# A change to a kernel

A Trainium2 kernel in raw Bass for eight cores. Each change is traced through the code before it is run; then its result is given, and at the end why.

## The inputs

From the reference program:

~~~python
kernel_name = 'mk_sandwich_d1_jaxref_1024_717a54'
~~~

The reference program's inputs, by name, type and shape, before any split over the cores:

~~~text
L0_attn_x: float32 [8, 4096, 1024]
L0_attn_norm1_w: float32 [1024]
L0_attn_norm1_b: float32 [1024]
L0_attn_gate_w: float32 [1024, 2048]
L0_attn_gate_b: float32 [2048]
L0_attn_state_w: float32 [1024, 1024]
L0_attn_state_b: float32 [1024]
L0_attn_out_w: float32 [1024, 1024]
L0_attn_out_b: float32 [1024]
L0_attn_norm2_w: float32 [1024]
L0_attn_norm2_b: float32 [1024]
L0_attn_mlp_w1: float32 [1024, 4096]
L0_attn_mlp_b1: float32 [4096]
L0_attn_mlp_w2: float32 [4096, 1024]
L0_attn_mlp_b2: float32 [1024]
L0_ffn_router_w: float32 [1024, 8]
L0_ffn_router_b: float32 [8]
L0_ffn_sw1: float32 [1024, 2048]
L0_ffn_sb1: float32 [2048]
L0_ffn_sw2: float32 [2048, 1024]
L0_ffn_sb2: float32 [1024]
L0_ffn_rw1: float32 [8, 1024, 2048]
L0_ffn_rb1: float32 [8, 2048]
L0_ffn_rw2: float32 [8, 2048, 1024]
L0_ffn_rb2: float32 [8, 1024]
~~~

## The kernel

This version passes the check below. Parts that the changes do not touch are left out, as marked.

~~~python
import numpy as np
from contextlib import ExitStack
import concourse.bass as bass
import concourse.mybir as mybir
from concourse.bass_utils import run_bass_kernel_spmd
F32 = mybir.dt.float32
BF16 = mybir.dt.bfloat16
I32 = mybir.dt.int32
AF = mybir.ActivationFunctionType
ALU = mybir.AluOpType
AX = mybir.AxisListType
D = 1024
DC = 8
TT = 512
TC = 4
HM = 4096
HF = 2048
NE = 8
# ... lines 19 to 24 stand in the diff
    man += [("mlp_w2", kq * 1024, fh * 512) for fh in range(2) for kq in range(4)]
    return man
def _ring_order(NT):
    order = [("out", 0, nh) for nh in range(2)]
    for t in range(NT):
        order += [("mlp1", t, q) for q in range(8)]
        if t + 1 < NT:
            order += [("out", t + 1, nh) for nh in range(2)]
        order += [("mlp2", t, i) for i in range(8)]
    return order
def build(S):
# ... lines 36 to 42 stand in the diff
    dy = nc.dram_tensor("y", [S, D], F32, kind="ExternalOutput")
    dw = {}
    for nm, shp in [
        ("gate_w", [D, 2 * D]), ("state_w", [D, D]), ("out_w", [D, D]),
        ("mlp_w1", [D, HM]), ("mlp_w2", [HM, D]),
        ("sw1", [D, HF]), ("sw2", [HF, D]), ("router_w", [D, NE]),
        ("rw1", [NE, D, HF]), ("rw2", [NE, HF, D]),
        ("state_b", [128, D]), ("out_b", [1, D]),
        ("mlp_b2", [1, D]), ("router_b", [1, NE]),
        ("sb2", [1, D]), ("rb2", [1, NE * D]),
        ("state_b_c", [128, 8]), ("gate_b_c", [128, 16]), ("mlp_b1_c", [128, 32]),
        ("sb1_c", [128, 16]), ("rb1_r", [NE * 128, 16]),
        ("n1w_c", [128, 8]), ("n1b_c", [128, 8]), ("n2w_c", [128, 8]), ("n2b_c", [128, 8]),
    ]:
        dw[nm] = nc.dram_tensor(nm, shp, F32, kind="ExternalInput")
    d_id = nc.dram_tensor("ident_f32", [128, 128], F32, kind="ExternalInput")
    d_bconst = nc.dram_tensor("bconst", [128, 512], BF16, kind="ExternalInput")
    d_slot0 = nc.dram_tensor("slot0", [NSL, 2], I32, kind="ExternalInput")
    d_pairs = nc.dram_tensor("pairs", [128, 4 * NCH], I32, kind="ExternalInput")
    d_iota = nc.dram_tensor("iotas", [128, 64], F32, kind="ExternalInput")
    man = _ring_pieces()
    ring = _ring_order(NT)
    RIDX = {k: g for g, k in enumerate(ring)}
    NPIECE = len(man)
    wcache = nc.dram_tensor("wcache", [NPIECE, 128, 4096], BF16, kind="Internal")
    ec1 = [nc.dram_tensor(f"ec1{h}", [NE * 128, 8192], BF16, kind="Internal") for h in "ab"]
    ec2 = [nc.dram_tensor(f"ec2{h}", [NE * 128, 8192], BF16, kind="Internal") for h in "ab"]
    sc1 = nc.dram_tensor("sc1", [128, 8 * HF], BF16, kind="Internal")
    sc2 = nc.dram_tensor("sc2", [128, 16 * D], BF16, kind="Internal")
    yd = nc.dram_tensor("yd", [NT, 128, 4096], BF16, kind="Internal")
    x1d = nc.dram_tensor("x1d", [S, D], F32, kind="Internal")
    xtd = nc.dram_tensor("xtd", [NT, 128, 4096], BF16, kind="Internal")
    xnd = nc.dram_tensor("xnd", [S, D], BF16, kind="Internal")
    sld = nc.dram_tensor("sld", [NSL, 2], I32, kind="Internal")
    ysd = nc.dram_tensor("ysd", [2 * S + NSL, D], F32, kind="Internal")
    ctx = ExitStack()
    sb = lambda n, s, d=F32: ctx.enter_context(nc.sbuf_tensor(n, s, d))
# ... lines 80 to 83 left out
    iotas = sb("iotas_s", [128, 64])
    IO_E, IO_E4, IO_P, IO_J = 0, 8, 16, 20
    rowsb = sb("rowsb", [1, 2048 + 16], BF16)
    rb2all = sb("rb2all", [NE + 1, 1024], BF16)
    w2kT = sb("w2kT", [NE + 1, S], BF16)
# ... lines 89 to 117 left out
    ridx = sb("ridx", [128, 2 * NCH], I32)
    wts = sb("wts", [128, 2 * NCH])
    cnt = sb("cnt", [128, 8])
    cnti = sb("cnti", [128, 8], I32)
# ... lines 122 to 131 stand in the diff
    pairs = sb("pairs_s", [128, 4 * NCH], I32)
    A0 = (nc.sbuf_base + 31) // 32 * 32
    K = 1024
    at = lambda n, off, s, d=F32: nc.alloc_sbuf_tensor_at(n, s, d, offset=A0 + off * K)
# ... lines 136 to 145 left out
    Bys = [at(f"Bys{i}", 152 + 8 * i, [128, 4096], BF16) for i in range(2)]
# ... lines 147 to 149 left out
    RS = [at(f"RS{i}", 8 * i if i < 4 else 112, [128, 4096], BF16) for i in range(NR)]
    H1 = [at("H1a", 32, [128, 8192], BF16), at("H1b", 136, [128, 8192], BF16)]
    M = [at("M0", 48, [128, 4096]), at("M1", 64, [128, 4096])]
    XB = at("XB", 96, [128, 4096])
    x2T = at("x2T", 120, [128, 4096], BF16)
# ... lines 155 to 162 stand in the diff
           [at("EW2ba", 80, [128, 8192], BF16), at("EW2bb", 96, [128, 8192], BF16)]]
    XG = [at(f"XG{i}", 128 + 2 * i, [128, D], BF16) for i in range(4)]
    OF = [at(f"OF{i}", 136 + 4 * i, [128, D]) for i in range(3)]
    RB = [at(f"RB{i}", 148 + i, [128, 16]) for i in range(2)]
    HE = [at(f"HE{i}", 152 + 8 * i, [128, 16 * GT], BF16) for i in range(2)]
    XT = [at(f"XT{i}", 168 + 4 * i, [128, 8 * GT], BF16) for i in range(2)]
    SW2 = at("SW2", 0, [128, 16 * D], BF16)
    SW1 = at("SW1", 48, [128, 8 * HF], BF16)
    HS = [at("HS0", 32, [128, 8192], BF16), at("HS1", 112, [128, 8192], BF16)]
    AC = [at(f"AC{i}", 80 + 4 * i, [128, D]) for i in range(4)]
    XR = [at(f"XR{i}", 96 + 4 * i, [128, D]) for i in range(3)]
    GA = [at(f"GA{i}", o, [128, D]) for i, o in enumerate((108, 128, 132, 136, 140, 144, 168, 172))]
    XL = [at("XL0", 160, [128, 4096], BF16), at("XL1", 152, [128, 4096], BF16)]
    h1 = lambda c, o0, o1: H1[c // 16][:, (c % 16) * 512 + o0:(c % 16) * 512 + o1]
# ... lines 177 to 190 stand in the diff
    sm = {n: ctx.enter_context(nc.semaphore(n)) for n in names}
# ... lines 192 to 199 stand in the diff
    on = lambda ap: bass.IndirectOffsetOnAxis(ap=ap, axis=0)
    kcn = lambda d, r0_, c0, n: d[r0_:r0_ + 1024, c0:c0 + n].rearrange("(c p) n -> p c n", p=128)
    PNO = {"out": 0, "mlp1": 2, "mlp2": 10}
    def piece_used(g):
        kind, t, i = ring[g]
        if kind == "out":
            return sm["p_out"], 8 * t + 4 * i + 4
        if kind == "mlp1":
            return sm["p_h1"], 32 * t + 4 * i + 4
# ... lines 209 to 215 stand in the diff
    convs += [(sc1.ap().rearrange("p (c n) -> p c n", n=HF)[:, :, h * 1024:(h + 1) * 1024],
               kcn(dw["sw1"].ap(), 0, h * 1024, 1024)) for h in range(2)]
    convs += [(sc2.ap().rearrange("p (c n) -> p c n", n=D)[:, h * 8:(h + 1) * 8, :],
               kcn(dw["sw2"].ap(), h * 1024, 0, 1024)) for h in range(2)]
    NCONV = len(convs)
    def sync_program(q):
        q.dma_start(fold(X0[0]), rows_t(dx, 0)).then_inc(c_x[0], 16)
        q.dma_start(ident[:, :], d_id.ap()).then_inc(sm["c_qb"], 16)
        for c0, name, n in cols:
            q.dma_start(colsb[:, c0:c0 + n], dw[name].ap()).then_inc(sm["c_qb"], 16)
# ... lines 226 to 241 stand in the diff
                q.wait_ge(sm["p_gate"], 16 * NT)
            elif g == NR - 1:
                q.wait_ge(sm["p_delta"], NT)
# ... lines 245 to 266 stand in the diff
                q.wait_ge(sm["p_sh"], 16 * (t - 1))
            q.dma_start(XL[t % 2][:, :], xtd.ap()[t]).then_inc(sm[f"c_xl{t % 2}"], 16)
        def load_rows(n):
            if n >= 4:
                q.wait_ge(sm["v_acc2"], 2 * (n - 4) + 2)
            for i in range(2):
                s = (2 * n + i) % 8
                q.dma_start(GA[s][:, :], ysd.ap()[i * S + n * 128:i * S + (n + 1) * 128, :]).then_inc(sm[f"c_ga{s}"], 16)
        def load_rest(n):
            if n >= 3:
# ... lines 277 to 282 stand in the diff
        q.wait_ge(sm["p_e1"], 16 * NG)
        q.dma_start(SW2[:, :], sc2.ap()).then_inc(sm["c_sw2"], 16)
        for n in range(3):
            load_rest(n)
        q.wait_ge(sm["p_e2"], 4 * NG)
        load_tile(1)
        for i in range(3):
            q.wait_ge(sm[f"c_of{i}"], 16 * (2 * NG // 3))
# ... lines 291 to 300 left out
                q.dma_start(chunk(dy, n), AC[tc][:, :]).then_inc(sm[f"c_y{tc}"], 16)
                if n + 3 < NCH:
                    load_rest(n + 3)
# ... lines 304 to 309 stand in the diff
            g.dma_start(gw3[:, :, i * 512:(i + 1) * 512],
                        kcn(dw["gate_w"].ap(), 0, i * 512, 512)).then_inc(sm[f"c_g{i}"], 16)
        for i in range(2):
            g.dma_start(st3[:, :, i * 512:(i + 1) * 512],
                        kcn(dw["state_w"].ap(), 0, i * 512, 512)).then_inc(sm[f"c_s{i}"], 16)
        g.wait_ge(sm["v_one"], 1)
        g.dma_start(rowsb[:, 0:1024], dw["out_b"].ap()).then_inc(sm["c_qgb"], 16)
        g.dma_start(rowsb[:, 1024:2048], dw["mlp_b2"].ap()).then_inc(sm["c_qgb"], 16)
        g.dma_start(rowsb[:, 2048:2048 + NE], dw["router_b"].ap()).then_inc(sm["c_qgb"], 16)
        g.dma_start(rb2all[0:NE, :],
                    dw["rb2"].ap()[0:1, :].rearrange("o (e f) -> (o e) f", f=D)).then_inc(sm["c_qgb"], 16)
        g.dma_start(rb2all[NE:NE + 1, :], dw["sb2"].ap()).then_inc(sm["c_qgb"], 16)
# ... lines 322 to 333 stand in the diff
                    src, k0, n0 = man[i]
# ... lines 335 to 371 stand in the diff
                for i in range(2):
                    k = i * NCH + n
# ... lines 374 to 392 stand in the diff
            for h in range(2):
                k = 2 * j + h
                g.indirect_dma_start(out=pt[:, 2 * k:2 * k + 2], out_offset=None, in_=sld.ap(),
                                     in_offset=on(oidx[:, h * NG + j:h * NG + j + 1])).then_inc(sm[f"c_pt{j % 3}"], 16)
        def load_x(j):
            par = j % 2
# ... lines 399 to 401 left out
            for h in range(2):
                k = 2 * j + h
                g.indirect_dma_start(out=XG[2 * par + h][:, :], out_offset=None, in_=xnd.ap(),
                                     in_offset=on(pt[:, 2 * k + 1:2 * k + 2])).then_inc(sm[f"c_xg{par}"], 16)
        def load_bias(j):
# ... lines 407 to 424 stand in the diff
                g.wait_ge(sm["v_of"], 2 * n + 2)
                g.indirect_dma_start(out=ysd.ap(), out_offset=on(pt[:, 4 * j + 2 * tc:4 * j + 2 * tc + 1]),
# ... lines 427 to 440 stand in the diff
            if j + 2 < NG:
                load_x(j + 2)
            if j >= 1:
                store_rows(j - 1)
            if j + 2 < NG:
                load_first(j + 2, 0)
                load_first(j + 2, 1)
# ... lines 448 to 453 stand in the diff
            g = RIDX[(kind, t, i)]
            pe.wait_ge(sm[f"c_r{g % NR}"], 16 * (g // NR + 1))
            return RS[g % NR]
        def tr1(t, fc):
            if fc >= 4:
                pe.wait_ge(sm["a_xnf"], 8 * t + fc - 4 + 1)
            elif t >= 1:
                pe.wait_ge(sm["a_gg"], 8 * (t - 1) + 4 + fc + 1)
            for tcj in range(TC):
                ins = pe.transpose(BK(fc % 4)[:, tcj * 128:(tcj + 1) * 128],
                                   Ftn[:, tcj * 1024 + fc * 128: tcj * 1024 + (fc + 1) * 128], ident[:, :])
            ins.then_inc(sm["p_tr1"], 1)
        def gate(t):
            pe.wait_ge(sm["v_xnb"], 8 * (t + 1))
            for half in range(2):
                for fo in range(8):
                    if t == 0 and fo % 4 == 0:
                        pe.wait_ge(sm[f"c_g{2 * half + fo // 4}"], 16)
                    if half == 1 and fo < 4:
                        pe.wait_ge(sm["v_xg"], 8 * t + 4 + fo + 1)
                    elif half == 0 and fo >= 4:
                        pe.wait_ge(sm["v_xg"], 8 * t + fo - 4 + 1)
                    elif half == 1:
                        pe.wait_ge(sm["a_gg"], 8 * t + fo - 4 + 1)
                    for kc in range(DC):
                        c0 = kc * 2048 + half * 1024 + fo * 128
                        ins = pe.matmul(BK(fo % 4), GW[:, c0:c0 + 128], Bxn[:, kc * 512:(kc + 1) * 512],
                                        start=(kc == 0), stop=(kc == DC - 1))
                    ins.then_inc(sm["p_gate"], 1)
        def delta(t):
# ... lines 484 to 487 left out
            for kc in range(DC):
                ins = pe.matmul(BK(7), wbar[:, kc * 128:(kc + 1) * 128], Bxn[:, kc * 512:(kc + 1) * 512],
                                start=(kc == 0), stop=(kc == DC - 1))
            ins.then_inc(sm["p_delta"], 1)
        def state(t, fo):
            if t == 0 and fo % 4 == 0:
                pe.wait_ge(sm[f"c_s{fo // 4}"], 16)
            if fo == 0:
                pe.wait_ge(sm["v_xg"], 8 * (t + 1))
                pe.wait_ge(sm["a_gg"], 8 * (t + 1))
            for which in range(2):
# ... lines 499 to 504 left out
                for kc in range(DC):
                    c0 = kc * 1024 + fo * 128
# ... lines 507 to 510 left out
        def out(t):
            pe.wait_ge(sm[f"c_yl{t % 2}"], 16 * (t // 2 + 1))
            for nh in range(2):
                ws = piece("out", t, nh)
                for tc in range(TC):
# ... lines 516 to 529 left out
                    pe.matmul(BK(2 + n % 2), ones_b, rowsb[0:1, nh * 512:(nh + 1) * 512],
                              start=False, stop=True).then_inc(sm["p_out"], 1)
        def tr2(t):
# ... lines 533 to 535 left out
            for fc in range(DC):
                if fc >= 3:
                    pe.wait_ge(sm["a_x2"], 8 * t + fc - 3 + 1)
# ... lines 539 to 542 left out
        def mlp1(t, q):
# ... lines 544 to 546 left out
            for fl in range(4):
                hc = 4 * q + fl
                if hc >= 2:
                    pe.wait_ge(sm["a_h1"], 32 * t + hc - 2 + 1)
# ... lines 551 to 553 left out
                ins.then_inc(sm["p_h1"], 1)
        def mlp2(t, fh):
            if fh == 0:
                pe.wait_ge(sm["a_h1"], 32 * (t + 1))
                if t >= 1:
                    pe.wait_ge(sm["v_fin"], 4 * t)
# ... lines 560 to 571 left out
        def tr3(t):
            pe.wait_ge(sm["v_tn4"], t + 1)
# ... lines 574 to 580 left out
        def router(t):
            pe.wait_ge(sm["v_fin"], 4 * (t + 1))
# ... lines 583 to 606 left out
        pe.wait_ge(sm["c_qb"], NQB)
        pe.wait_ge(sm["v_tn"], 1)
        for fc in range(DC):
            tr1(0, fc)
        for t in range(NT):
# ... lines 612 to 614 left out
            if more:
                pe.wait_ge(sm["v_tn"], t + 2)
                for fc in range(4):
                    tr1(t + 1, fc)
            for fo in range(8):
# ... lines 620 to 623 left out
                if not more and fo == 3:
                    pe.wait_ge(sm["c_qgb"], NQGB)
                    out(0)
        tr2(0)
        for t in range(NT):
# ... lines 629 to 633 left out
            mlp1(t, 6)
            if t >= 1:
                router(t - 1)
            mlp1(t, 7)
# ... lines 638 to 653 left out
    def tensor_experts(pe):
        def transposed(j):
            par = j % 2
            pe.wait_ge(sm[f"c_xg{par}"], 32 * (j // 2 + 1))
            if j >= 2:
                pe.wait_ge(sm["p_e1"], 16 * (j - 1))
            for q in range(2):
                if j >= 1:
                    pe.wait_ge(sm["a_he"], 16 * (j - 1) + 13 + q)
                for kk in range(4):
                    for h in range(2):
                        ins = pe.transpose(BKB(q)[:, kk * GT + h * 128:kk * GT + (h + 1) * 128],
                                           XG[2 * par + h][:, (4 * q + kk) * 128:(4 * q + kk + 1) * 128], identb)
                ins.then_inc(sm["p_xt"], 1)
        pe.wait_ge(sm["a_wt"], NT)
        transposed(0)
        for j in range(NG):
            par = j % 2
# ... lines 672 to 681 stand in the diff
                    pe.wait_ge(sm["a_he"], 16 * (j - 1) + 12 + hc + 1)
                w = EW1[par][hc // 8]
                for kc in range(DC):
                    o = kc * 1024 + (hc % 8) * 128
                    ins = pe.matmul(BK(hc % 4)[:, 0:GT], w[:, o:o + 128],
                                    XT[par][:, kc * GT:(kc + 1) * GT], start=(kc == 0), stop=(kc == DC - 1))
                ins.then_inc(sm["p_e1"], 1)
            if j + 1 < NG:
# ... lines 690 to 699 stand in the diff
                        pe.wait_ge(sm["v_of"], 4 * (j - 1) + n + 1)
                    for k in range(8):
                        kl = 8 * h + k
                        ins = pe.matmul(BK(4 + n), HE[par][:, kl * GT + tc * 128:kl * GT + (tc + 1) * 128],
                                        EW2[par][h][:, k * D + fh * 512:k * D + (fh + 1) * 512],
# ... lines 705 to 709 left out
    def tensor_shared(pe):
        def first(t):
            pe.wait_ge(sm[f"c_xl{t % 2}"], 16 * (t // 2 + 1))
            for hc in range(16):
                if 16 * t + hc >= 4:
                    pe.wait_ge(sm["a_sh"], 16 * t + hc - 4 + 1)
                for kc in range(DC):
                    ins = pe.matmul(BK(hc % 4), SW1[:, kc * HF + hc * 128:kc * HF + (hc + 1) * 128],
                                    XL[t % 2][:, kc * 512:(kc + 1) * 512], start=(kc == 0), stop=(kc == DC - 1))
                ins.then_inc(sm["p_sh"], 1)
        pe.wait_ge(sm["c_sw1"], 16)
        pe.wait_ge(sm["a_he"], 16 * NG)
        first(0)
        pe.wait_ge(sm["c_sw2"], 16)
        pe.wait_ge(sm["v_of"], 4 * NG)
        for t in range(NT):
            if t + 1 < NT:
                first(t + 1)
            pe.wait_ge(sm["a_sh"], 16 * (t + 1))
            for tc in range(TC):
                for fh in range(2):
# ... lines 731 to 734 left out
                    for kl in range(16):
                        pe.matmul(BK(bk), HS[t % 2][:, kl * 512 + tc * 128:kl * 512 + (tc + 1) * 128],
                                  SW2[:, kl * D + fh * 512:kl * D + (fh + 1) * 512], start=(kl == 0), stop=False)
                    pe.matmul(BK(bk), w2kT[:, t * TT + tc * 128:t * TT + (tc + 1) * 128],
                              rb2all[:, fh * 512:(fh + 1) * 512], start=False, stop=True).then_inc(sm["p_sw2"], 1)
    def scalar_program(s):
        def xnf(t, fc):
            s.wait_ge(sm["p_tr1"], 8 * t + fc + 1)
            s.activation(XNF[:, fc * 512:(fc + 1) * 512], BK(fc % 4), AF.Identity,
                         scale=colsb[:, CB_N1W + fc:CB_N1W + fc + 1],
                         bias=colsb[:, CB_N1B + fc:CB_N1B + fc + 1]).then_inc(sm["a_xnf"], 1)
        def to_x2(t):
            for fc in range(DC):
                s.wait_ge(sm["p_tr2"], 8 * t + fc + 1)
                s.activation(x2T[:, fc * 512:(fc + 1) * 512], BK(fc % 3), AF.Identity,
                             scale=colsb[:, CB_N2W + fc:CB_N2W + fc + 1],
                             bias=colsb[:, CB_N2B + fc:CB_N2B + fc + 1]).then_inc(sm["a_x2"], 1)
# ... lines 752 to 757 left out
        s.wait_ge(sm["c_qb"], NQB)
        s.wait_ge(sm["v_one"], 1)
        for fc in range(DC):
            xnf(0, fc)
        for t in range(NT):
# ... lines 763 to 773 left out
            else:
                s.wait_ge(sm["v_scan"], 8 * t)
# ... lines 776 to 780 left out
            if t + 1 < NT:
                s.wait_ge(sm["v_xg"], 8 * (t + 1))
# ... lines 783 to 785 left out
        for t in range(NT):
            for hc in range(32):
                if t == 0 and hc == 16:
                    s.wait_ge(sm["v_scan"], 8 * NT)
                s.wait_ge(sm["p_h1"], 32 * t + hc + 1)
                s.activation(h1(hc, 0, 512), BK(hc % 2), AF.Gelu,
                             bias=colsb[:, CB_MLP1 + hc:CB_MLP1 + hc + 1]).then_inc(sm["a_h1"], 1)
# ... lines 793 to 800 left out
        for j in range(NG):
            par = j % 2
            s.wait_ge(sm[f"c_rb{par}"], 16 * (j // 2 + 1))
            if j >= 2:
                s.wait_ge(sm["p_e2"], 4 * (j - 1))
            for hc in range(16):
                s.wait_ge(sm["p_e1"], 16 * j + hc + 1)
                s.activation(HE[par][:, hc * GT:(hc + 1) * GT], BK(hc % 4)[:, 0:GT], AF.Gelu,
                             bias=RB[par][:, hc:hc + 1]).then_inc(sm["a_he"], 1)
        for t in range(NT):
            for hc in range(16):
                s.wait_ge(sm["p_sh"], 16 * t + hc + 1)
                if hc == 0 and t < 2:
                    s.wait_ge(sm["p_e2"], 4 * NG)
                elif hc == 0:
                    s.wait_ge(sm["p_sw2"], 8 * (t - 1))
                s.activation(HS[t % 2][:, hc * 512:(hc + 1) * 512], BK(hc % 4), AF.Gelu,
                             bias=colsb[:, CB_SB1 + hc:CB_SB1 + hc + 1]).then_inc(sm["a_sh"], 1)
    def vector_program(v):
# ... lines 820 to 850 left out
        def stats0(t):
            c0, q0 = TC * t, 4 * (t % 2)
# ... lines 853 to 864 left out
        def normed0(t):
            if t >= 1:
                v.wait_ge(sm["p_tr1"], 8 * t)
            normed(Ftn, X0[t % 2], cols4(mean0, TC * t), cols4(r01, 4 * (t % 2))).then_inc(sm["v_tn"], 1)
        def to_bf16(t, fc):
            v.wait_ge(sm["a_xnf"], 8 * t + fc + 1)
            v.tensor_copy(Bxn[:, fc * 512:(fc + 1) * 512], XNF[:, fc * 512:(fc + 1) * 512]).then_inc(sm["v_xnb"], 1)
        def residual(t):
            v.wait_ge(sm[f"c_m{t % 2}"], 16 * (t // 2 + 1))
            normed(M[t % 2], M[t % 2], cols4(mean0, TC * t), cols4(r0, TC * t))
            v.drain()
        def after_out(t):
            m = M[t % 2]
            for n in range(8):
                nh, tc = n // 4, n % 4
                o = tc * 1024 + nh * 512
                v.wait_ge(sm["p_out"], 8 * t + n + 1)
                v.tensor_tensor(m[:, o:o + 512], BK(2 + n % 2), m[:, o:o + 512], ALU.add).then_inc(sm["v_mid"], 1)
# ... lines 883 to 892 left out
        def after_mlp(t, fh):
            m = M[t % 2]
            for tc in range(TC):
                o = tc * 1024 + fh * 512
                v.wait_ge(sm["p_mlp"], 8 * t + 4 * fh + tc + 1)
                v.tensor_tensor(m[:, o:o + 512], BK(4 + tc), m[:, o:o + 512], ALU.add).then_inc(sm["v_bout"], 1)
# ... lines 899 to 903 left out
        def leave(t):
            m = M[t % 2]
            aggregate(stx, mvx)
            newton(rr[:, :], mvx[:, 1:8:2], 4)
            normed(m, m, cols4(mvx, 0, 2), cols4(rr, 0))
            v.drain()
            v.wait_ge(sm["c_xb"], 16 * (t + 1))
            for tc in range(TC):
                ins = v.tensor_tensor(XB[:, tc * 1024:(tc + 1) * 1024], XB[:, tc * 1024:(tc + 1) * 1024],
                                      m[:, tc * 1024:(tc + 1) * 1024], ALU.add)
            ins.then_inc(sm["v_x1"], 1)
            v.drain()
            stats(XB, sta, mva)
            newton(rr[:, :], mva[:, 1:8:2], 4)
            if t >= 1:
                v.wait_ge(sm["c_xn"], 16 * t)
                v.wait_ge(sm["p_tr3"], 4 * t)
            normed(tn4, XB, cols4(mva, 0, 2), cols4(rr, 0)).then_inc(sm["v_tn4"], 1)
            if t >= 1:
                v.wait_ge(sm["c_xt"], 16 * t)
                v.wait_ge(sm["p_rt"], t)
            for i in range(4):
                v.wait_ge(sm["p_tr3"], 4 * t + i + 1)
                v.tensor_copy(xT[:, i * 1024:(i + 1) * 1024], BKB(4 + i)).then_inc(sm["v_fin"], 1)
            v.drain()
# ... lines 929 to 932 left out
        v.drain()
        v.engine_nop().then_inc(sm["v_one"], 1)
        stats0(0)
# ... lines 936 to 952 stand in the diff
                normed0(t + 1)
            for fo in range(8):
                v.wait_ge(sm["a_silu"], 8 * t + fo + 1)
                v.tensor_tensor(Bxg[:, fo * 512:(fo + 1) * 512], BK(fo % 4),
                                XNF[:, fo * 512:(fo + 1) * 512], ALU.mult).then_inc(sm["v_xg"], 1)
            if t == 0:
# ... lines 959 to 963 left out
                v.tensor_tensor(wbarf[:, 0:8], wbarf[:, 0:8], wbarf[:, 8:16], ALU.add)
                v.drain()
                v.tensor_scalar(wbarf[:, 0:8], wbarf[:, 0:8], 1.0 / D, None, ALU.mult)
                v.drain()
                v.tensor_copy(wbar[:, :].rearrange("p (c n) -> p c n", n=128),
                              wbarf[:, 0:8].unsqueeze(2).to_broadcast([128, 8, 128])).then_inc(sm["v_wbar"], 1)
# ... lines 970 to 973 left out
            for fo in range(8):
                if fo == 0:
                    v.wait_ge(sm["a_ds"], t + 1)
                    if t >= 2:
                        v.wait_ge(sm[f"c_ys{par}"], 16 * (t // 2))
# ... lines 979 to 982 left out
                v.scalar_tensor_tensor(UR[fo % 2][:, :], BK(4 + (2 * fo) % 4), bias, drep[:, :],
                                       ALU.add, ALU.mult).then_inc(sm["v_u"], 1)
                v.wait_ge(sm["p_state"], 16 * t + 2 * fo + 2)
                v.drain()
                v.scalar_tensor_tensor(DR[fo % 2][:, :], BK(4 + (2 * fo + 1) % 4), bias, UR[fo % 2][:, :],
                                       ALU.add, ALU.mult).then_inc(sm["v_dbu"], 1)
# ... lines 989 to 994 left out
                v.tensor_tensor_scan(Bys[par][:, fo * 512:(fo + 1) * 512], darep[:, :], DR[fo % 2][:, :], init,
                                     ALU.mult, ALU.add).then_inc(sm["v_scan"], 1)
# ... lines 997 to 1023 left out
    def vector_routing(v):
# ... lines 1025 to 1044 left out
        def routed(t):
# ... lines 1046 to 1052 left out
            v.tensor_tensor(g3(px), g3(px), per_c(smr, 8), ALU.mult)
            v.drain()
            first_of_max(px, w1c, tmp, oh1)
            v.scalar_tensor_tensor(px[:, :], oh1[:, :], -2.0, px[:, :], ALU.mult, ALU.add)
            v.drain()
            first_of_max(px, w2c, tmp, oh2)
            v.tensor_tensor(mb[:, :], oh1[:, :], oh2[:, :], ALU.add).then_inc(sm["v_mb"], 1)
            if t >= 1:
                v.wait_ge(sm["p_wt"], t)
            v.tensor_tensor(g3(w2k), g3(oh1), w1c.unsqueeze(2).to_broadcast([128, TC, NE]), ALU.mult)
            v.tensor_tensor(g3(tmp), g3(oh2), w2c.unsqueeze(2).to_broadcast([128, TC, NE]), ALU.mult)
            v.drain()
            v.tensor_tensor(w2k[:, :], w2k[:, :], tmp[:, :], ALU.add).then_inc(sm["v_w2k"], 1)
        def ranked(t):
            v.wait_ge(sm["p_rank"], t + 1)
            v.drain()
            v.tensor_tensor(g3(tmp), BK(3)[:, 0:32].rearrange("p (c e) -> p c e", e=NE), per_e(runb, 0), ALU.add)
            v.drain()
            v.tensor_tensor(runb[:, :], BK(3)[:, 32:40], runb[:, :], ALU.add)
            v.tensor_tensor(oh1[:, :], oh1[:, :], tmp[:, :], ALU.mult)
            v.tensor_tensor(oh2[:, :], oh2[:, :], tmp[:, :], ALU.mult)
            v.drain()
            v.reduce_sum(smr[:, 16:20], g3(oh1), axis=AX.X)
            v.reduce_sum(smr[:, 20:24], g3(oh2), axis=AX.X)
            v.drain()
            v.tensor_copy(ridx[:, TC * t:TC * t + TC], smr[:, 16:20])
# ... lines 1079 to 1088 stand in the diff
        v.tensor_scalar(cnti[:, :], cnt[:, :], float(GT - 1), None, ALU.add)
# ... lines 1090 to 1100 stand in the diff
        v.drain()
        v.reduce_sum(tS[:, :], j3(t4), axis=AX.X)
# ... lines 1103 to 1116 stand in the diff
        def transposed(j):
            par = j % 2
            for q in range(2):
                v.wait_ge(sm["p_xt"], 2 * j + q + 1)
                v.tensor_copy(XT[par][:, q * 4 * GT:(q + 1) * 4 * GT], BKB(q)).then_inc(sm["v_xt"], 1)
        v.wait_ge(sm["c_xn"], 16 * NT)
        v.wait_ge(sm["c_xt"], 16 * NT)
        transposed(0)
        for j in range(NG):
            if j + 1 < NG:
# ... lines 1127 to 1134 left out
    def vector_shared(v, newton):
        for n in range(NCH):
# ... lines 1137 to 1143 left out
            for fh in range(2):
                o = slice(fh * 512, (fh + 1) * 512)
                v.wait_ge(sm["p_sw2"], 2 * n + fh + 1)
                v.scalar_tensor_tensor(ac[:, o], GA[s1][:, o], wts[:, n:n + 1], BK(4 + (2 * n + fh) % 4),
                                       ALU.mult, ALU.add).then_inc(sm["v_acc1"], 1)
                v.drain()
                v.scalar_tensor_tensor(ac[:, o], GA[s2][:, o], wts[:, NCH + n:NCH + n + 1], ac[:, o],
                                       ALU.mult, ALU.add).then_inc(sm["v_acc2"], 1)
# ... lines 1152 to 1160 left out
            v.tensor_tensor(ac[:, :], ac[:, :], XR[n % 3][:, :], ALU.add).then_inc(sm["v_out"], 1)
# ... lines 1162 to 1179 left out
def make_inputs(full, b, S):
    import ml_dtypes
    f = full
    NG = (2 * S) // GT + NE - 1
# ... lines 1184 to 1192 left out
    iotas = np.zeros((128, 64), np.float32)
# ... lines 1194 to 1198 left out
    im = {
# ... lines 1200 to 1204 left out
        "state_b": np.tile(f["L0_attn_state_b"].reshape(1, D), (128, 1)),
# ... lines 1206 to 1223 left out
def kernel(**inputs):
    S = inputs["L0_attn_x"].shape[1]
# ... lines 1226 to 1231 left out
~~~

## The check

Each version is built for the chip and then run in the instruction-level simulator with its race detector on. The run must end, and the outputs must be finite and agree with the reference within bounds. A version can fail by a data race, a semaphore race, a deadlock, NaN or inf, wrong values, a read of memory that it has not written, or a refusal by the build. The simulator fills memory that was never written with NaN and refuses most reads of bytes that still belong to an earlier tile.

## Change 1, to the kernel above

~~~diff
--- before.py
+++ after.py
@@ -19,6 +19,7 @@
 EPS = 1e-5
 GT = 256
 NR = 5
+FAR = 1 << 20
 def _ring_pieces():
     man = [("out_w", 0, nh * 512) for nh in range(2)]
     man += [("mlp_w1", 0, q * 512) for q in range(8)]
@@ -36,7 +37,6 @@
     NT = S // TT
     NCH = S // 128
     NG = (2 * S) // GT + NE - 1
-    NX = NG - NE
     NSL = NE * S + NG * GT
     nc = bass.Bass("TRN2", target_bir_lowering=False)
     dx = nc.dram_tensor("x", [S, D], F32, kind="ExternalInput")
@@ -122,10 +122,10 @@
     ntl = sb("ntl", [128, 8])
     cum = sb("cum", [128, 8])
     one8 = sb("one8", [128, 8])
-    tE = sb("tE", [128, NX])
-    tS = sb("tS", [128, NX])
-    tN = sb("tN", [128, NX])
-    tB = sb("tB", [128, NX])
+    tE = sb("tE", [128, NG])
+    tS = sb("tS", [128, NG])
+    tN = sb("tN", [128, NG])
+    tB = sb("tB", [128, NG])
     widx = sb("widx", [128, NG], I32)
     oidx = sb("oidx", [128, 2 * NG], I32)
     pt = sb("pt", [128, 4 * NG], I32)
@@ -155,8 +155,8 @@
     xT = at("xT", 128, [128, 4096], BF16)
     ysL = [at(f"ysL{i}", 152 + 8 * i, [128, 4096], BF16) for i in range(2)]
     tn4 = at("tn4", 168, [128, 4096], BF16)
-    t3 = at("t3", 152, [128, NX * 8])
-    t4 = at("t4", 153, [128, NX * 8])
+    t3 = at("t3", 152, [128, NG * 8])
+    t4 = at("t4", 154, [128, NG * 8])
     EW1 = [[at("EW1aa", 0, [128, 8192], BF16), at("EW1ab", 16, [128, 8192], BF16)],
            [at("EW1ba", 48, [128, 8192], BF16), at("EW1bb", 64, [128, 8192], BF16)]]
     EW2 = [[at("EW2aa", 32, [128, 8192], BF16), at("EW2ab", 112, [128, 8192], BF16)],
@@ -177,14 +177,15 @@
     psum = ctx.enter_context(nc.psum_tensor("pall", [128, 4096], F32))
     BK = lambda i: psum[:, 512 * i:512 * (i + 1)]
     BKB = lambda i: psum[:, 512 * i:512 * (i + 1)].bitcast(BF16)
-    names = """c_qb c_qgb c_sl0 c_g0 c_g1 c_g2 c_g3 c_s0 c_s1 c_x0 c_x1l c_ys0 c_ys1 c_ysl
-        c_rc c_r0 c_r1 c_r2 c_r3 c_r4 c_m0 c_m1 c_xb c_yl0 c_yl1 c_x1 c_xn c_xt c_conv c_sca
+    names = """c_qb c_qgb c_sl0 c_g0 c_g1 c_g2 c_g3 c_s0 c_s1 c_x0 c_x1l c_ys0 c_ys1
+        c_rc c_r0 c_r1 c_r2 c_r3 c_r4 c_m0 c_m1 c_xb c_yl0 c_yl1 c_x1 c_xn c_xt c_sca c_sb
+        c_cv0 c_cv1 c_cv2 c_cv3 c_cv4 c_cv5 c_cv6 c_cv7 c_cv8
         p_tr1 p_gate p_delta p_state p_out p_tr2 p_h1 p_m2k p_mlp p_tr3 p_rt p_rank p_wt
         a_xnf a_silu a_gg a_ds a_da a_x2 a_h1 a_exp a_wt
         v_bbar v_wbar v_tn v_xnb v_xg v_u v_dbu v_scan v_mid v_tn2 v_bout v_x1 v_tn4 v_fin
         v_sub v_mb v_w2k v_idx v_one v_tab0 v_tab
         c_pt0 c_pt1 c_pt2 c_xg0 c_xg1 c_w10a c_w10b c_w11a c_w11b c_w20a c_w20b c_w21a c_w21b
-        c_f10a c_f10b c_f11a c_f11b c_f20a c_f20b c_f21a c_f21b
+        c_f1a c_f1b c_f2a c_f2b
         c_rb0 c_rb1 c_of0 c_of1 c_of2 p_xt p_e1 p_e2a p_e2 v_xt a_he v_of
         c_sw1 c_sw2 c_xl0 c_xl1 c_ga0 c_ga1 c_ga2 c_ga3 c_ga4 c_ga5 c_ga6 c_ga7 c_xr0 c_xr1 c_xr2
         c_y0 c_y1 c_y2 c_y3 p_sh p_sw2 a_sh v_acc1 v_acc2 v_out""".split()
@@ -192,8 +193,8 @@
     c_x = [sm["c_x0"], sm["c_x1l"]]
     c_w1 = [[sm[f"c_w1{par}{h}"] for h in "ab"] for par in range(2)]
     c_w2 = [[sm[f"c_w2{par}{h}"] for h in "ab"] for par in range(2)]
-    c_f1 = [[sm[f"c_f1{par}{h}"] for h in "ab"] for par in range(2)]
-    c_f2 = [[sm[f"c_f2{par}{h}"] for h in "ab"] for par in range(2)]
+    c_f1 = [sm[f"c_f1{h}"] for h in "ab"]
+    c_f2 = [sm[f"c_f2{h}"] for h in "ab"]
     rows_t = lambda d, t: d.ap()[t * TT:(t + 1) * TT, :].rearrange("(tc p) f -> p tc f", p=128)
     fold = lambda buf: buf[:, :].rearrange("p (tc f) -> p tc f", f=D)
     chunk = lambda d, c: d.ap()[c * 128:(c + 1) * 128, :]
@@ -209,7 +210,7 @@
         return sm["p_m2k"], 8 * t + i + 1
     cols = [(CB_STATE, "state_b_c", 8), (CB_GATE, "gate_b_c", 16), (CB_MLP1, "mlp_b1_c", 32), (CB_SB1, "sb1_c", 16),
             (CB_N1W, "n1w_c", 8), (CB_N1B, "n1b_c", 8), (CB_N2W, "n2w_c", 8), (CB_N2B, "n2b_c", 8)]
-    NQB, NQGB = 16 * (5 + len(cols)), 16 * 6
+    NQB, NQGB = 16 * (4 + len(cols)), 16 * 6
     convs = [(ec[h].ap()[e * 128:(e + 1) * 128, :].rearrange("p (c n) -> p c n", n=1024),
               kcn(dw["rw1"].ap()[e], 0, h * 1024, 1024) if ec is ec1 else kcn(dw["rw2"].ap()[e], h * 1024, 0, 1024))
              for e in range(NE) for ec in (ec1, ec2) for h in range(2)]
@@ -226,16 +227,23 @@
         q.dma_start(bconst[:, :], d_bconst.ap()).then_inc(sm["c_qb"], 16)
         q.dma_start(pairs[:, :], d_pairs.ap()).then_inc(sm["c_qb"], 16)
         q.dma_start(iotas[:, :], d_iota.ap()).then_inc(sm["c_qb"], 16)
-        q.dma_start(Bys[0][:, 0:2 * D].bitcast(F32), dw["state_b"].ap()).then_inc(sm["c_qb"], 16)
+        q.wait_ge(sm["v_tn"], 1)
         q.dma_start(fold(X0[1]), rows_t(dx, 1)).then_inc(c_x[1], 16)
+        q.dma_start(Bys[0][:, 0:2 * D].bitcast(F32), dw["state_b"].ap()).then_inc(sm["c_sb"], 16)
         q.dma_start(sld.ap(), d_slot0.ap()).then_inc(sm["c_sl0"], 16)
         for t in range(NT):
             if t + 2 < NT:
                 q.wait_ge(sm["v_tn"], t + 1)
                 q.dma_start(fold(X0[t % 2]), rows_t(dx, t + 2)).then_inc(c_x[t % 2], 16)
+            else:
+                q.wait_ge(sm["v_tn"], t + 1)
+                q.dma_start(fold(M[t % 2]), rows_t(dx, t % 2)).then_inc(sm[f"c_m{t % 2}"], 16)
             if t >= 1:
                 q.wait_ge(sm["v_scan"], 8 * t)
                 q.dma_start(yd.ap()[t - 1], Bys[(t - 1) % 2][:, :]).then_inc(sm[f"c_ys{(t - 1) % 2}"], 16)
+        q.wait_ge(sm["c_ys0"], 16 * (NT // 2))
+        q.wait_ge(sm["v_xg"], 8 * (NT - 1) + 1)
+        q.dma_start(ysL[0][:, :], yd.ap()[0]).then_inc(sm["c_yl0"], 16)
         q.wait_ge(sm["c_rc"], 16 * NPIECE)
         for g, (kind, t, i) in enumerate(ring):
             if g == 0:
@@ -245,22 +253,51 @@
             if g >= NR:
                 q.wait_ge(*piece_used(g - NR))
             q.dma_start(RS[g % NR][:, :], wcache.ap()[PNO[kind] + i]).then_inc(sm[f"c_r{g % NR}"], 16)
+            if g == NR - 1:
+                q.wait_ge(sm["v_xg"], 8 * NT)
+                q.dma_start(fold(XB), rows_t(dx, 0)).then_inc(sm["c_xb"], 16)
+            elif g == NR + 1:
+                q.wait_ge(sm["v_scan"], 8 * NT)
+                q.dma_start(yd.ap()[NT - 1], Bys[1][:, :]).then_inc(sm["c_ys1"], 16)
+                q.wait_ge(sm["c_ys1"], 16 * (NT // 2))
+                q.dma_start(ysL[1][:, :], yd.ap()[1]).then_inc(sm["c_yl1"], 16)
+            if g >= NR:
+                moves(q, *ring[g - NR])
         sync_last(q)
+    def moves(q, kind, t, i):
+        if kind == "out" and i == 1 and t >= 1 and t + 1 < NT:
+            q.wait_ge(sm["p_out"], 8 * t + 8)
+            q.dma_start(ysL[(t + 1) % 2][:, :], yd.ap()[t + 1]).then_inc(sm[f"c_yl{(t + 1) % 2}"], 16)
+        if kind == "mlp1" and t >= 1 and i == 2:
+            leave_x1(q, t - 1)
+        if kind == "mlp1" and t >= 1 and i == 4:
+            leave_norm(q, t - 1)
+        if kind == "mlp1" and t >= 1 and i == 7:
+            leave_xt(q, t - 1)
+    def leave_x1(q, t):
+        q.wait_ge(sm["v_x1"], t + 1)
+        q.dma_start(rows_t(x1d, t), fold(XB)).then_inc(sm["c_x1"], 16)
+        if t + 2 < NT:
+            q.dma_start(fold(M[t % 2]), rows_t(dx, t + 2)).then_inc(sm[f"c_m{t % 2}"], 16)
+    def leave_norm(q, t):
+        q.wait_ge(sm["v_tn4"], t + 1)
+        q.dma_start(rows_t(xnd, t), fold(tn4)).then_inc(sm["c_xn"], 16)
+        if t + 1 < NT:
+            q.wait_ge(sm["c_x1"], 16 * (t + 1))
+            q.dma_start(fold(XB), rows_t(dx, t + 1)).then_inc(sm["c_xb"], 16)
+    def leave_xt(q, t):
+        q.wait_ge(sm["v_fin"], 4 * (t + 1))
+        q.dma_start(xtd.ap()[t], xT[:, :]).then_inc(sm["c_xt"], 16)
     def sync_last(q):
-        first = lambda ec, e, h: ec[h].ap()[e * 128:(e + 1) * 128, :]
-        q.wait_ge(sm["c_conv"], 16 * NCONV)
+        q.wait_ge(sm["c_cv0"], 64)
         q.wait_ge(sm["p_mlp"], 8 * NT)
         for h in range(2):
-            q.dma_start(EW1[0][h][:, :], first(ec1, 0, h)).then_inc(c_f1[0][h], 16)
+            q.dma_start(EW1[0][h][:, :], ec1[h].ap()[0:128, :]).then_inc(c_f1[h], 16)
         for h in range(2):
-            q.dma_start(EW2[0][h][:, :], first(ec2, 0, h)).then_inc(c_f2[0][h], 16)
-        q.wait_ge(sm["v_x1"], NT)
-        for h in range(2):
-            q.dma_start(EW1[1][h][:, :], first(ec1, 1, h)).then_inc(c_f1[1][h], 16)
-        q.wait_ge(sm["v_tn4"], NT)
-        q.wait_ge(sm["c_x1"], 16 * NT)
-        for h in range(2):
-            q.dma_start(EW2[1][h][:, :], first(ec2, 1, h)).then_inc(c_f2[1][h], 16)
+            q.dma_start(EW2[0][h][:, :], ec2[h].ap()[0:128, :]).then_inc(c_f2[h], 16)
+        leave_x1(q, NT - 1)
+        leave_norm(q, NT - 1)
+        leave_xt(q, NT - 1)
         q.wait_ge(sm["c_xt"], 16 * NT)
         def load_tile(t):
             if t >= 2:
@@ -277,6 +314,7 @@
                 q.wait_ge(sm["v_out"], n - 3 + 1)
             q.dma_start(XR[n % 3][:, :], chunk(x1d, n)).then_inc(sm[f"c_xr{n % 3}"], 16)
         q.wait_ge(sm["p_e1"], 16 * (NG - 1))
+        q.wait_ge(sm["c_cv8"], 64)
         q.dma_start(SW1[:, :], sc1.ap()).then_inc(sm["c_sw1"], 16)
         q.wait_ge(sm["p_e2"], 4 * (NG - 1))
         load_tile(0)
@@ -304,6 +342,9 @@
         for tc in range(TC):
             q.wait_ge(sm[f"c_y{tc}"], 16 * NT)
     def gpsimd_program(g):
+        def cast(i):
+            dst, source = convs[i]
+            g.dma_start(dst, source).then_inc(sm[f"c_cv{i // 4}"], 16)
         gw3 = GW[:, :].rearrange("p (c n) -> p c n", n=2048)
         st3 = STW[:, :].rearrange("p (c n) -> p c n", n=1024)
         for i in range(4):
@@ -322,12 +363,7 @@
         g.dma_start(routw[:, :].rearrange("p (c j) -> p c j", j=NE),
                     dw["router_w"].ap().rearrange("(c p) j -> p c j", p=128),
                     allow_slow_non_contiguous=True).then_inc(sm["c_qgb"], 16)
-        done = 0
-        def cast_until(n):
-            for dst, source in convs[done:n]:
-                g.dma_start(dst, source).then_inc(sm["c_conv"], 16)
-            return n
-        for t in range(NT):
+        for t in range(NT - 1):
             g.wait_ge(sm["p_state"], 16 * t + 1)
             if t < 2:
                 for i in range(9 * t, 9 * t + 9):
@@ -335,37 +371,10 @@
                     g.dma_start(wcache.ap()[i].rearrange("p (c n) -> p c n", n=512),
                                 kcn(dw[src].ap(), k0, n0, 512)).then_inc(sm["c_rc"], 16)
             else:
-                done = cast_until(4 * (t - 1))
-            if t == NT - 2:
-                g.wait_ge(sm["v_tn"], NT - 1)
-                g.dma_start(fold(M[0]), rows_t(dx, 0)).then_inc(sm["c_m0"], 16)
-            if t == NT - 1:
-                g.wait_ge(sm["v_tn"], NT)
-                g.dma_start(fold(M[1]), rows_t(dx, 1)).then_inc(sm["c_m1"], 16)
-                g.wait_ge(sm["c_ys0"], 16 * (NT // 2))
-                g.wait_ge(sm["v_xg"], 8 * (NT - 1) + 1)
-                g.dma_start(ysL[0][:, :], yd.ap()[0]).then_inc(sm["c_yl0"], 16)
-                g.wait_ge(sm["v_xg"], 8 * NT)
-                g.dma_start(fold(XB), rows_t(dx, 0)).then_inc(sm["c_xb"], 16)
-        g.wait_ge(sm["v_scan"], 8 * NT)
-        g.dma_start(yd.ap()[NT - 1], Bys[1][:, :]).then_inc(sm["c_ysl"], 16)
-        g.wait_ge(sm["c_ysl"], 16)
-        g.wait_ge(sm["c_ys1"], 16 * (NT // 2 - 1))
-        g.dma_start(ysL[1][:, :], yd.ap()[1]).then_inc(sm["c_yl1"], 16)
+                for i in range(3 * (t - 2), 3 * (t - 1)):
+                    cast(i)
         g.wait_ge(sm["c_sl0"], 16)
         g.wait_ge(sm["c_qb"], NQB)
-        def leave(t):
-            g.wait_ge(sm["v_x1"], t + 1)
-            g.dma_start(rows_t(x1d, t), fold(XB)).then_inc(sm["c_x1"], 16)
-            if t + 2 < NT:
-                g.dma_start(fold(M[t % 2]), rows_t(dx, t + 2)).then_inc(sm[f"c_m{t % 2}"], 16)
-            g.wait_ge(sm["v_tn4"], t + 1)
-            g.dma_start(rows_t(xnd, t), fold(tn4)).then_inc(sm["c_xn"], 16)
-            if t + 1 < NT:
-                g.wait_ge(sm["c_x1"], 16 * (t + 1))
-                g.dma_start(fold(XB), rows_t(dx, t + 1)).then_inc(sm["c_xb"], 16)
-            g.wait_ge(sm["v_fin"], 4 * (t + 1))
-            g.dma_start(xtd.ap()[t], xT[:, :]).then_inc(sm["c_xt"], 16)
         def scatter_ids(t):
             g.wait_ge(sm["v_idx"], t + 1)
             for n in range(TC * t, TC * t + TC):
@@ -374,19 +383,17 @@
                     g.indirect_dma_start(out=sld.ap(), out_offset=on(ridx[:, k:k + 1]),
                                          in_=pairs[:, 2 * k:2 * k + 2], in_offset=None).then_inc(sm["c_sca"], 16)
         for t in range(NT):
-            if 1 <= t < NT - 1:
-                g.wait_ge(sm["p_out"], 8 * t + 8)
-                g.dma_start(ysL[(t + 1) % 2][:, :], yd.ap()[t + 1]).then_inc(sm[f"c_yl{(t + 1) % 2}"], 16)
-            if t >= 1:
-                leave(t - 1)
-            if t < 6:
-                done = cast_until(min(NCONV, done + 2))
+            g.wait_ge(sm["p_h1"], 32 * t + 16)
+            cast(15 + 2 * t)
+            cast(16 + 2 * t)
+            if t == 0:
+                cast(31)
             if t >= 1:
                 scatter_ids(t - 1)
-        leave(NT - 1)
         scatter_ids(NT - 1)
-        gpsimd_experts(g)
-    def gpsimd_experts(g):
+        gpsimd_experts(g, cast)
+    def gpsimd_experts(g, cast):
+        bound = g.to_reg(NE * 128 - 1)
         g.wait_ge(sm["c_sca"], 16 * 8 * NT)
         g.wait_ge(sm["v_tab0"], 1)
         def load_pairs(j):
@@ -407,18 +414,27 @@
             if j >= 2:
                 g.wait_ge(sm["a_he"], 16 * (j - 1))
             g.indirect_dma_start(out=RB[j % 2][:, :], out_offset=None, in_=dw["rb1_r"].ap(),
-                                 in_offset=on(widx[:, j:j + 1])).then_inc(sm[f"c_rb{j % 2}"], 16)
+                                 in_offset=on(widx[:, j:j + 1]),
+                                 bounds_check=bound, oob_is_err=False).then_inc(sm[f"c_rb{j % 2}"], 16)
         def load_first(j, h):
-            g.wait_ge(sm["p_e1"], 16 * (j - 2) + 8 * (h + 1))
+            if j >= 2:
+                g.wait_ge(sm["p_e1"], 16 * (j - 2) + 8 * (h + 1))
+            else:
+                g.wait_ge(sm["v_x1"], NT)
             g.indirect_dma_start(out=EW1[j % 2][h][:, :], out_offset=None, in_=ec1[h].ap(),
-                                 in_offset=on(widx[:, j:j + 1])).then_inc(c_w1[j % 2][h], 16)
+                                 in_offset=on(widx[:, j:j + 1]),
+                                 bounds_check=bound, oob_is_err=False).then_inc(c_w1[j % 2][h], 16)
         def load_second(j, h):
-            if h == 0:
+            if j < 2:
+                g.wait_ge(sm["v_tn4"], NT)
+                g.wait_ge(sm["c_x1"], 16 * NT)
+            elif h == 0:
                 g.wait_ge(sm["p_e2a"], j - 1)
             else:
                 g.wait_ge(sm["p_e2"], 4 * (j - 1))
             g.indirect_dma_start(out=EW2[j % 2][h][:, :], out_offset=None, in_=ec2[h].ap(),
-                                 in_offset=on(widx[:, j:j + 1])).then_inc(c_w2[j % 2][h], 16)
+                                 in_offset=on(widx[:, j:j + 1]),
+                                 bounds_check=bound, oob_is_err=False).then_inc(c_w2[j % 2][h], 16)
         def store_rows(j):
             for tc in range(2):
                 n = 2 * j + tc
@@ -427,14 +443,20 @@
                                      in_=OF[n % 3][:, :], in_offset=None).then_inc(sm[f"c_of{n % 3}"], 16)
         load_pairs(0)
         g.wait_ge(sm["c_xn"], 16 * NT)
+        g.wait_ge(sm["c_xt"], 16 * NT)
         load_x(0)
         load_bias(0)
+        g.wait_ge(sm["v_tab"], 1)
         load_pairs(1)
         load_pairs(2)
+        for e in range(NE):
+            g.wait_ge(sm[f"c_cv{e}"], 64)
         load_x(1)
         load_bias(1)
-        g.wait_ge(sm["v_tab"], 1)
-        g.wait_ge(sm["c_conv"], 16 * NCONV)
+        load_first(1, 0)
+        load_first(1, 1)
+        load_second(1, 0)
+        load_second(1, 1)
         for j in range(NG):
             if j + 3 < NG:
                 load_pairs(j + 3)
@@ -448,6 +470,8 @@
                 load_bias(j + 2)
                 load_second(j + 2, 0)
                 load_second(j + 2, 1)
+            if j < 4:
+                cast(4 * NE + j)
         store_rows(NG - 1)
     def tensor_program(pe):
         def piece(kind, t, i):
@@ -672,10 +696,10 @@
             pe.wait_ge(sm["v_xt"], 2 * (j + 1))
             for hc in range(16):
                 if hc % 8 == 0:
-                    if j < 2:
-                        pe.wait_ge(c_f1[par][hc // 8], 16)
+                    if j == 0:
+                        pe.wait_ge(c_f1[hc // 8], 16)
                     else:
-                        pe.wait_ge(c_w1[par][hc // 8], 16 * (j // 2))
+                        pe.wait_ge(c_w1[par][hc // 8], 16 * ((j + 1) // 2))
                 if hc >= 4:
                     pe.wait_ge(sm["a_he"], 16 * j + hc - 4 + 1)
                 elif j >= 1:
@@ -690,10 +714,10 @@
                 transposed(j + 1)
             for h in range(2):
                 pe.wait_ge(sm["a_he"], 16 * j + 8 * (h + 1))
-                if j < 2:
-                    pe.wait_ge(c_f2[par][h], 16)
+                if j == 0:
+                    pe.wait_ge(c_f2[h], 16)
                 else:
-                    pe.wait_ge(c_w2[par][h], 16 * (j // 2))
+                    pe.wait_ge(c_w2[par][h], 16 * ((j + 1) // 2))
                 for n in range(4):
                     tc, fh = n // 2, n % 2
                     if j >= 1 and h == 0:
@@ -936,17 +960,17 @@
         normed0(0)
         v.wait_ge(sm["c_qb"], NQB)
         v.tensor_copy(runb[:, :], iotas[:, IO_E4:IO_E4 + 8])
+        for fc in range(DC):
+            to_bf16(0, fc)
+        v.wait_ge(sm["c_sb"], 16)
         v.reduce_sum(bbar[:, :], Bys[0][:, 0:2 * D].bitcast(F32), axis=AX.X)
-        v.tensor_scalar(widx[:, 0:NE], iotas[:, IO_J:IO_J + NE], 128.0, iotas[:, IO_P:IO_P + 1], ALU.mult, ALU.add)
+        v.tensor_copy(widx[:, 0:1], iotas[:, IO_P:IO_P + 1])
         for h in range(2):
-            v.tensor_scalar(oidx[:, h * NG:h * NG + NE], iotas[:, IO_E4:IO_E4 + NE],
-                            iotas[:, IO_P + h:IO_P + h + 1], None, ALU.add)
+            v.tensor_copy(oidx[:, h * NG:h * NG + 1], iotas[:, IO_P + h:IO_P + h + 1])
         v.drain()
         v.engine_nop().then_inc(sm["v_tab0"], 1)
         v.tensor_scalar(bbar[:, :], bbar[:, :], 1.0 / D, None, ALU.mult).then_inc(sm["v_bbar"], 1)
         stats0(1)
-        for fc in range(DC):
-            to_bf16(0, fc)
         for t in range(NT):
             par = t % 2
             if t + 1 < NT:
@@ -1079,10 +1103,10 @@
             v.tensor_copy(ridx[:, NCH + TC * t:NCH + TC * t + TC], smr[:, 20:24]).then_inc(sm["v_idx"], 1)
         return logits_max, routed, ranked
     def vector_tables(v):
-        by_j = lambda buf: buf[:, IO_J:IO_J + NX].unsqueeze(2).to_broadcast([128, NX, NE])
-        by_e = lambda buf: buf[:, 0:NE].unsqueeze(1).to_broadcast([128, NX, NE])
+        by_j = lambda buf, c0: buf[:, c0:c0 + NG].unsqueeze(2).to_broadcast([128, NG, NE])
+        by_e = lambda buf: buf[:, 0:NE].unsqueeze(1).to_broadcast([128, NG, NE])
         j3 = lambda buf: buf[:, :].rearrange("p (j e) -> p j e", e=NE)
-        ioj = iotas[:, IO_J:IO_J + NX]
+        ioj = iotas[:, IO_J:IO_J + NG]
         v.drain()
         v.tensor_tensor(cnt[:, :], runb[:, :], iotas[:, IO_E4:IO_E4 + NE], ALU.subtract)
         v.drain()
@@ -1090,11 +1114,11 @@
         v.drain()
         v.tensor_scalar(cnti[:, :], cnti[:, :], 8, None, ALU.logical_shift_right)
         v.drain()
-        v.tensor_scalar(ntl[:, :], cnti[:, :], -1.0, 0.0, ALU.add, ALU.max)
+        v.tensor_scalar(ntl[:, :], cnti[:, :], 1.0, None, ALU.max)
         v.drain()
         v.tensor_tensor_scan(cum[:, :], one8[:, :], ntl[:, :], 0.0, ALU.mult, ALU.add)
         v.drain()
-        v.tensor_tensor(j3(t3), by_j(iotas), by_e(cum), ALU.is_ge)
+        v.tensor_tensor(j3(t3), by_j(iotas, IO_J), by_e(cum), ALU.is_ge)
         v.drain()
         v.reduce_sum(tE[:, :], j3(t3), axis=AX.X)
         v.tensor_tensor(j3(t4), j3(t3), by_e(ntl), ALU.mult)
@@ -1103,14 +1127,17 @@
         v.tensor_scalar(tN[:, :], tE[:, :], float(NE - 1), 128.0, ALU.min, ALU.mult)
         v.drain()
         v.tensor_tensor(tS[:, :], ioj, tS[:, :], ALU.subtract)
-        v.tensor_scalar(widx[:, NE:NG], tN[:, :], iotas[:, IO_P:IO_P + 1], None, ALU.add)
-        v.drain()
-        v.tensor_scalar(tS[:, :], tS[:, :], float(GT), float(GT), ALU.mult, ALU.add)
-        v.drain()
+        v.tensor_tensor(tB[:, 2:NG], tN[:, 2:NG], tN[:, 0:NG - 2], ALU.is_equal)
+        v.drain()
+        v.scalar_tensor_tensor(tN[:, 2:NG], tB[:, 2:NG], float(FAR), tN[:, 2:NG], ALU.mult, ALU.add)
+        v.tensor_scalar(tS[:, :], tS[:, :], float(GT), None, ALU.mult)
+        v.drain()
+        v.tensor_scalar(widx[:, 1:NG], tN[:, 1:NG], iotas[:, IO_P:IO_P + 1], None, ALU.add)
         v.scalar_tensor_tensor(tB[:, :], tE[:, :], float(S), tS[:, :], ALU.mult, ALU.add)
         v.drain()
         for h in range(2):
-            v.tensor_scalar(oidx[:, h * NG + NE:(h + 1) * NG], tB[:, :], iotas[:, IO_P + h:IO_P + h + 1], None, ALU.add)
+            v.tensor_scalar(oidx[:, h * NG + 1:(h + 1) * NG], tB[:, 1:NG], iotas[:, IO_P + h:IO_P + h + 1],
+                            None, ALU.add)
         v.drain()
         v.engine_nop().then_inc(sm["v_tab"], 1)
     def vector_experts(v):
~~~

### Trace

1. Inventory, in diff order.
- `FAR = 1 << 20` appears and `NX` goes. `tE/tS/tN/tB` become `[128, NG]`, `t3/t4` become `[128, NG*8]`, and `t4` moves to offset 154.
- Semaphores: `c_ysl` and `c_conv` go, `c_sb` and `c_cv0..8` come, and `c_f1*`/`c_f2*` shrink to two halves each.
- `NQB` drops by 16. `state_b` now counts on `c_sb`, and X0[1] waits `v_tn`.
- The M, XB, ysL, x1d, xnd and xtd moves pass from the gpsimd queue to the sync queue (`moves`, `leave_*`).
- `sync_last` loads expert 0 only. SW1 waits `c_cv8`.
- gpsimd gets a new cast schedule, bounds-checked gathers, and tile 1 loads.
- PE thresholds become `(j+1)//2`. The vector prologue is reordered, and the tables cover all NG tiles.

2. Sizes. The old casts end at 36 (`4*(t-1)` at the last t, plus 12). `NCONV` = 32+4 = 36, so 4(NT-2)+12 = 36 gives NT = 8, S = 4096, NCH = 32, NG = 39. `t3` takes 39*8*4 = 1248 bytes, more than 1 KiB, and `t4` sits 2 KiB later, so they stay apart. `IO_J+NG` = 59, within 64 columns. The `iotas` fill is left out, but `make_inputs` computes its own NG. The four tables grow by about 128 bytes in all. The semaphore list counts to about 135, under the 256 on the core, of which some are reserved.

3. Prologue. `c_qb` now gets ident, 8 cols, bconst, pairs and iotas: 12 DMAs, and `NQB` = 16*(4+8). All are issued before sync's `q.wait_ge(sm["v_tn"], 1)`. Can that wait close a cycle? `normed0(0)` increments `v_tn` from X0[0], whose load is the first DMA. Vector then runs `to_bf16(0, fc)`, which needs `a_xnf`, which needs `p_tr1`, which needs `c_qb` and `v_tn` 1. None of these needs `state_b`. `bbar` is read after `v.wait_ge(sm["c_sb"], 16)`. `stats0(1)` follows, and X0[1] is already issued. No cycle.

4. Sync's first loop. At t = 6 it waits `v_tn` 7 and loads M[0]; at t = 7 it waits `v_tn` 8 and loads M[1]. The old gpsimd path also carried `p_state` waits. Could M overlap something only those guarded? The phase-one layout lines are left out. The explicit guard in both versions is `v_tn`, and the rotation `fold(X0[t % 2])` uses the same condition, which fits M lying on X0. Stores for t-1 = 0..6 give `c_ys0` 64 and `c_ys1` 48; yd[7] takes `c_ys1` to 64 = 16*(NT//2). Vector's largest wait on `c_ys1` is 48 at t = 7, and the fourth increment comes only after `v_scan` 64, so no wait can be met by the wrong store. ysL[0] keeps `c_ys0` 64 and `v_xg` 57.

5. Ring. Pieces 0..4 load, then XB after `v_xg` 64. g = 5 waits `p_out` 4 and g = 6 waits `p_out` 8. Do these block PE? `out(0)` needs pieces 0 and 1, `c_yl0` and M[0], all already issued. Only after g = 6 does sync wait `v_scan` 64, store yd[7], wait `c_ys1` 64 and load ysL[1]. `out(1)` needs that load but comes after `mlp1(0)`, so PE can finish the scans first.

6. `moves`, middle trip t = 1. `mlp1` q = 0..7 are ring 20..27, `out` 2 is 28, 29. After g = 27, `ring[22]` is i = 2: sync waits `v_x1` 1. By then PE has all of `mlp1(1)` and cannot be starved. Vector's `leave(0)` needs `c_xb` 16, issued at g = 4. After g = 29, i = 4: it waits `v_tn4` 1, stores xnd, waits `c_x1` 16, reloads XB. At i = 7 it waits `v_fin` 4, which `router(0)` already needed before `mlp1(1,7)`. `leave(1)` then wants `c_xn` 16, `c_xt` 16 and `c_xb` 32, all issued. M[0] gets rows 2 after `v_x1` 1, before `residual(2)`. At t = 7, i = 7 is handled at `mlp2(7,4)`, so every move has a ring slot; tile 7 goes in `sync_last`.

7. A removed wait: sync no longer waits `c_x1` 16*NT, yet `load_rest` reads x1d. Is that a race? gpsimd's `load_second(1, h)` waits `c_x1` 16*NT; PE at j = 1 waits the resulting `c_w2[1]`; sync waits `p_e1` 16*38 before any `load_rest`. The chain orders the store before the read. XB's bytes under EW2[1][1] are guarded by the same wait plus `v_tn4`.

8. Casts. t = 2..6 issue 0..14. The second loop issues 15+2t and 16+2t for t = 0..7, which is 15..30, and 31 at t = 0. j = 0..3 issue 32..35. Each `c_cv` gets four increments and is awaited only at 64, the full count that the Trainium skill's DMA page says means all data landed. Expert 0's load waits `c_cv0`, the gathers wait `c_cv0..7`, SW1 waits `c_cv8`.

9. Tables. `ntl = max(tiles, 1)`, and the sum is at most 32+7 = 39 = NG. `cum[0]` is at least 1, so tile 0 is expert 0, matching `widx[:, 0:1]` = p, `oidx` = p and p+128, and sync's expert 0 load. Base = `tE*S + (j - start)*GT`; past the end tE = 8 lands in the NG*GT padding. FAR plus at most 1023 is exact in fp32. The comparison into `tB` is drained before `tN` changes, and `tN` is drained before `widx`. `tB[:, :]` is rewritten after the next drain.

10. Skipped gathers. A tile whose expert equals that of j-2 gets an index above 1023, and `oob_is_err=False` leaves the buffer. Does that buffer hold the right weights? The parity buffer is last written by j-2 or its equal ancestor; j = 0 comes from sync (RB[0] from `load_bias(0)`), j = 1 is always in range. No memory stays unwritten. That the skipped DMA still increments its semaphore is builder behaviour not printed.

11. Thresholds: j = 1 gives 16 on parity 1, j = 2 gives 16 on parity 0, j = 3 gives 32, j = 38 gives 16*19 for loads 2..38. Counts match. `load_pairs(1)`, `load_bias(1)` and tile 1 gathers follow `v_tab`; only column 0 is read earlier, and the tables write columns from 1 on (`h*NG+1`). XG over xT is covered by `c_xt` 16*NT and by the `c_sca` wait, which follows the last `router`.

12. Weighing. No missing order, miscounted semaphore or cycle was found. The riskiest new access is x1d read without a direct `c_x1` wait, closed by `g.wait_ge(sm["c_x1"], 16 * NT)` through `c_w2` and `p_e1`. The remaining doubt is the left-out phase-one layout and the bounds-checked gather. The forecast is a pass.

Verdict before the run: it passes the check (chance of passing: 80 in 100).

### Result

The version passed the check. It also gave the right result on a Trainium2 chip.

## Why change 1 passed

A near version failed with a data race:

~~~text
RaceCondition: Single-core race (core 0)
WRITE(XG0_86) without proper synchronization with prior op READ(xT_72) that updates c_xt to 128, but this WRITE only waited on c_xt >= 112. Both are SDMA packets (numbered per (queue, engine) ring, over the whole run, in the order their producers registered them): prior is packets on HWDGE queue of SP (qSPDynamicHW) engines 0,1,2,3,4,5,6,7,8,9,10,11,12,13,14,15 (#225 on engine 0); current is packets on SWDGE queue 0 (qPoolDynamic) engines 0,1,2,3,4,5,6,7,8,9,10,11,12,13,14,15 (#120 on engine 0): different DMA queues, and nothing but a waited semaphore orders packets across queues. Remedy: wait [cut]
[cut]
~~~

From that version to this one:

~~~diff
--- before.py
+++ after.py
@@ -385,7 +385,8 @@
         for t in range(NT):
             g.wait_ge(sm["p_h1"], 32 * t + 16)
-            cast(15 + t)
+            cast(15 + 2 * t)
+            cast(16 + 2 * t)
             if t == 0:
-                cast(23)
+                cast(31)
             if t >= 1:
                 scatter_ids(t - 1)
@@ -441,11 +442,7 @@
                 g.indirect_dma_start(out=ysd.ap(), out_offset=on(pt[:, 4 * j + 2 * tc:4 * j + 2 * tc + 1]),
                                      in_=OF[n % 3][:, :], in_offset=None).then_inc(sm[f"c_of{n % 3}"], 16)
-        def casts_ready(j):
-            if j < NE - 1:
-                g.wait_ge(sm[f"c_cv{j}"], 64)
-            elif j == S // GT:
-                g.wait_ge(sm[f"c_cv{NE - 1}"], 64)
         load_pairs(0)
         g.wait_ge(sm["c_xn"], 16 * NT)
+        g.wait_ge(sm["c_xt"], 16 * NT)
         load_x(0)
         load_bias(0)
@@ -453,6 +450,6 @@
         load_pairs(1)
         load_pairs(2)
-        casts_ready(0)
-        casts_ready(1)
+        for e in range(NE):
+            g.wait_ge(sm[f"c_cv{e}"], 64)
         load_x(1)
         load_bias(1)
@@ -469,5 +466,4 @@
                 store_rows(j - 1)
             if j + 2 < NG:
-                casts_ready(j + 2)
                 load_first(j + 2, 0)
                 load_first(j + 2, 1)
@@ -475,6 +471,6 @@
                 load_second(j + 2, 0)
                 load_second(j + 2, 1)
-            if 24 + j < NCONV:
-                cast(24 + j)
+            if j < 4:
+                cast(4 * NE + j)
         store_rows(NG - 1)
     def tensor_program(pe):
~~~

It could most easily have broken where `XG` is laid over `xT`. `xT`'s store to `xtd` moved from the gpsimd queue to sync: `leave_xt` issues `q.dma_start(xtd.ap()[t], xT[:, :])`. `XG0` and `xT` both start at offset 128, so `load_x(0)` overwrites bytes the last store reads. `g.wait_ge(sm["c_xt"], 16 * NT)` before `load_x(0)` keeps this right: 16 * 8 = 128, the full count of eight stores.

The near version lacks that line. Its message names the pair: a write to `XG0` against the sync queue's read of `xT` that brings `c_xt` to 128, with only 112 waited. The 112 likely came from vector's `v.wait_ge(sm["c_xt"], 16 * t)` at t = 7, reached through later semaphores; `v_fin` proves `xT` was written, not that its store had finished reading.

In the earlier passing kernel `leave(NT - 1)` issued this store on gpsimd's own queue, ahead of `load_x(0)`. That likely protected it; lines in `load_x` are left out. The rule is the message's: nothing but a waited semaphore orders packets across queues. The Trainium skill's DMA page likewise leaves completion semaphores as the ordering. The cast edits do not touch the named pair.

The trace in hindsight. Step 11 decided it, closing `XG` over `xT` with "`c_xt` 16*NT"; step 12 instead ranked `x1d` riskiest, a chain that also holds. Two slips of wording. Step 3, "`bbar` is read after", holds of the later `tensor_scalar`, but the read of `state_b` that the wait guards is the `reduce_sum`, which writes `bbar` and reads `Bys[0]`. Step 5, "PE can finish the scans": `vector_program` issues `tensor_tensor_scan`; PE only feeds it. Step 2's equation alone gives only NT of at least 8, since the old casts are capped by `min(NCONV, done + 2)`; the message's 128, which is 16 * NT, fixes it at 8. The counts recompute: NT 8, NG 39, 12 prologue DMAs, 135 semaphores, casts 0 to 35, 19 loads for j = 38. Step 4 guessed M's place on X0 from left-out lines; step 5's PE order is partly left out; step 10 left open whether a skipped gather still increments. The pass does not show where M lies, but it found no race or deadlock at these places, and a skipped gather must still increment for PE's later waits on `c_w1` and `c_w2` to be met; the chip gave the right result.

To carry over. When a store moves to another DMA queue, find each later DMA on a different queue that overwrites the store's source buffer and check that its queue waits, directly or through a chain of semaphores, for the store's full completion count, not for the semaphore that announced the data.
